# A change to a kernel

A Trainium2 kernel in raw Bass. Each change is traced through the code before it is run; then its result is given, and at the end why.

## The inputs

The reference program's inputs, by name, type and shape:

~~~text
x: float32 [3125, 256]
src: int32 [50000]
dst: int32 [50000]
edge_attr_64: float32 [50000, 64]
edge_weight: float32 [50000]
edge_weight_n2: float32 [50000]
L0_gnn_gamma: float32 [256]
L0_gnn_beta: float32 [256]
L0_gnn_W_in: float32 [256, 256]
L0_gnn_b_in: float32 [256]
L0_gnn_W_out: float32 [256, 256]
L0_gnn_b_out: float32 [256]
L0_gnn_W_x2i: float32 [512, 512]
L0_gnn_b_x2i: float32 [512]
L0_gnn_W_h2h: float32 [256, 512]
L1_gnn_Wl: float32 [3, 256, 256]
L1_gnn_bl: float32 [3, 256]
L1_gnn_Wr: float32 [3, 256, 256]
L1_gnn_We: float32 [3, 256, 64]
L1_gnn_be: float32 [3, 256]
L2_gnn_W_pre: float32 [256, 256]
L2_gnn_b_pre: float32 [256]
L2_gnn_W1: float32 [256, 256]
L2_gnn_b1: float32 [256]
L2_gnn_W2: float32 [256, 256]
L2_gnn_b2: float32 [256]
L2_gnn_W_post: float32 [256, 256]
L2_gnn_b_post: float32 [256]
L3_gnn_W: float32 [256, 256]
L3_gnn_b: float32 [256]
L3_gnn_gamma: float32 [256]
L3_gnn_beta: float32 [256]
~~~

## The kernel

This version passes the check below. Parts that the changes do not touch are left out, as marked.

~~~python
import math
from contextlib import ExitStack
import concourse.bass as bass
from concourse import mybir
F32 = mybir.dt.float32
F16 = mybir.dt.float16
BF16 = mybir.dt.bfloat16
I32 = mybir.dt.int32
U32 = mybir.dt.uint32
ALU = mybir.AluOpType
ACT = mybir.ActivationFunctionType
AX = mybir.AxisListType
P = 125
EPS = 1e-5
WIDE = 4
EC = 8
QUAD = 4
PIECES = 5
SUMS = 5
SC = 10
EXACT = 2048
def places(events):
    return {e: n + 1 for n, e in enumerate(events)}
def build_gnn(nc, x, src, dst, edge_attr, edge_w, edge_w2, gamma0, beta0, W_in, b_in, W_out, b_out, W_x2i, b_x2i,
              W_h2h, Wl, bl, Wr, We, be, W_pre, b_pre, W1, b1, W2, b2, W_post, b_post, W3, b3, gamma3, beta3, out):
    N, D = x.shape
    NT = N // P
    E, EA = edge_attr.shape
    ET = E // P
    CH = ET // EC
    AW = EA + 1
    COLS = WIDE * P
    LAYERS = Wl.shape[0]
    HALVES = D // 128
    RANGES = [(r * WIDE, min(WIDE, NT - r * WIDE)) for r in range(-(-NT // WIDE))]
    NR = len(RANGES)
    ROWS = NT // PIECES
    ZERO, REPEAT = 1000, 6
    SLAB = 128 * ZERO * REPEAT
    CELLS = -(-(N * N + QUAD * P) // SLAB) * SLAB
    in_mat = nc.dram_tensor("in_mat", [CELLS, 2], F32, kind="Internal").ap()
    out_mat = nc.dram_tensor("out_mat", [CELLS, 1], F32, kind="Internal").ap()
    count_mat = nc.dram_tensor("count_mat", [N, N], F16, kind="Internal").ap()
    sum_tab = [nc.dram_tensor(f"sum_tab{q}", [N + P, AW], F32, kind="Internal").ap() for q in range(SUMS)]
    attr_val = nc.dram_tensor("attr_val", [P, ET * AW], F32, kind="Internal").ap()
    sums_T = nc.dram_tensor("sums_T", [AW, N], F32, kind="Internal").ap()
    deg_rows = nc.dram_tensor("deg_rows", [2, N], F32, kind="Internal").ap()
    STEPS = [(0, r, m) for r in range(NR) for m in ("in", "out")] + [(p, r, "count") for p in range(1, 7) for r in range(NR)]
    LAST_OF = {}
    for m, (p, r, _) in enumerate(STEPS):
        LAST_OF[p, r] = m
    EPI = [(p, r) for p in range(7) for r in range(NR)]
    OUTS = {0: ["O"], 1: ["O"], 2: ["O"], 3: ["O", "O2"], 4: ["O"], 5: ["O", "O2"], 6: []}
    TRS = {0: ["T"], 1: ["T"], 2: ["T"], 3: ["T", "T2"], 4: [], 5: ["T2"], 6: []}
    AT = 3
    TR_AT = places(["w%d" % i for i in range(2 * LAYERS + LAYERS)] + [("feat", t) for t in range(NT)]
# ... lines 57 to 59 left out
    OUT_AT = places(["mean", "var"] + [("feat", t) for t in range(NT)]
                    + [(p, r, s, k) for p, r in EPI for s in OUTS[p] for k in range(RANGES[r][1])])
    NORM = [(p, r) for p, r in EPI if p in (0, 3, 5)]
    GATE_AT = places([(p, r, k) for p, r in NORM for k in range(RANGES[r][1])])
    NORM_AT = places(NORM + [("F", t) for t in range(NT)])
    NAT_AT = places([("feat", t) for t in range(NT)]
                    + [(p, r, k) for p, r in EPI if 1 <= p <= 5 for k in range(RANGES[r][1])])
    AGR_AT = places([(p, r) for p, r in EPI if p >= 4])
    LOAD = {}
# ... lines 69 to 77 left out
    ROW_AT = {}
# ... lines 79 to 83 left out
    with ExitStack() as ctx:
        def sb(name, shape, dt=F32):
            return ctx.enter_context(nc.sbuf_tensor(name, shape, dt))
        def sem(name):
            return ctx.enter_context(nc.semaphore(name))
        psum = ctx.enter_context(nc.psum_tensor("psum", [128, 8, 512], F32))
        X = sb("X", [128, NT * D])
        B = [sb(f"B{i}", [128, NT * D]) for i in range(3)]
        ring = sb("ring", [128, 5 * ROWS * COLS])
        agg = sb("agg", [128, 2, 2, COLS])
        xT = sb("xT", [128, 2, COLS])
        rowbuf = sb("rowbuf", [128, 4 * COLS])
        wl0 = sb("wl0", [128, 8 * 512])
        wl1 = sb("wl1", [128, LAYERS * 4 * D])
        wE = sb("wE", [AW, LAYERS * D])
        brow = sb("brow", [6, 2 * D])
        ident = sb("ident", [128, 128])
        ident16 = sb("ident16", [128, 128], F16)
        gate = sb("gate", [128, 2, 512])
        cols = sb("cols", [128, 6, 2])
        small = sb("small", [128, 320])
        nat = lambda t_: t_[0:P, :].rearrange("p (t f) -> p t f", t=NT)
        Xn, Bn = nat(X), [nat(b) for b in B]
        K = 7
# ... lines 108 to 115 left out
        w_pre, w_1, w_2, w_post = (w3(wl0, i * 512, 2, D) for i in range(4))
        w_3 = w3(wl0, 2048, 2, D)
        w_preT = w3(wl0, 2560, 2, D)
        w_fold = w_pre
        w_lT = [w3(wl1, (2 * l) * 512, 2, D) for l in range(LAYERS)]
        w_rT = [w3(wl1, (2 * l + 1) * 512, 2, D) for l in range(LAYERS)]
        bias_row = {"io": 0, "x2i": 1, 0: 2, 1: 3, 2: 4, "post": 5, "fold": 0}
        c_pre, c_1, c_2, c_3, c_gamma, c_beta = (cols[:, i, :] for i in range(6))
        so = [0]
        def tiny(n, parts=P):
            so[0] += n
            return small[0:parts, so[0] - n:so[0]]
        mv = tiny(2 * WIDE).rearrange("p (k c) -> p k c", c=2)
        bn6 = tiny(6 * WIDE).rearrange("p (k c) -> p k c", c=6)
        std, rstd = tiny(WIDE), tiny(WIDE)
# ... lines 131 to 136 left out
        top = tiny(2 * NR)
        low_, most, top1 = tiny(1), tiny(1), tiny(1)
        scale, unscale, power, unused = tiny(1, 128), tiny(1, 128), tiny(1, 128), tiny(1, 128)
        peak, power2 = tiny(2), tiny(2, 128)
        scale0 = tiny(2, 128)
        ROOM = 2.0 ** -max(0, math.ceil(math.log2(2 * E / 65504)))
        flag = tiny(1).bitcast(I32)
        at_sum_now = [tiny(SC).bitcast(U32) for _ in range(2)]
        mv3 = gate[:, 0, 0:4].rearrange("p (h c) -> p h c", c=2)
        std3, scale3, shift3 = gate[:, 0, 4:6], gate[:, 0, 6:8], gate[:, 0, 8:10]
        acc = lambda m: psum[:, 2 * (m % 2):2 * (m % 2) + 2, 0:COLS]
        trp = psum[:, 4:6, 0:512]
        outp = lambda n: psum[0:P, 6 + n % 2, :]
        ro = [0]
        def carve(n):
            ro[0] += n
            return ring[0:P, ro[0] - n:ro[0]]
# ... lines 154 to 195 left out
        def row_slots(m, j):
            r = STEPS[m][1]
            one = 2 * COLS if r < NR - 1 else 2 * RANGES[r][1] * P
            base = LOAD[False, m, j][0] * 2 * ROWS * COLS
            return ring[0:P, base:base + ROWS * one].rearrange("p (t x) -> p t x", t=ROWS)
        def slot(m, j, wide=False):
            p, r, what = STEPS[m]
            s, w = LOAD[wide, m, j][0], RANGES[r][1] * P
            if p and wide:
                a = ring[0:P, s * 2 * ROWS * COLS:s * 2 * ROWS * COLS + 2 * ROWS * w]
                return a.rearrange("p (t n c) -> p t n c", t=ROWS, c=2)
            if p == 0:
                a = row_slots(m, j)
                return a.rearrange("p t (n c) -> p t n c", c=2)[:, :, 0:w] if what == "in" else a[:, :, 0:w]
            base = s * ROWS * COLS
            return ring[0:P, base:base + ROWS * COLS].bitcast(F16)[:, 0:ROWS * w].rearrange("p (t n) -> p t n", t=ROWS)
        def split_slot(m, j):
            p, r, what = STEPS[m]
            w, a = RANGES[r][1] * P, row_slots(m, j)
            if what == "in":
                return a.bitcast(F16).rearrange("p t (n c) -> p t n c", c=4)[:, :, 0:w, 0:2]
            half = a.shape[2] // 2
            return a[:, :, half:half + w].bitcast(F16).rearrange("p t (c n) -> p t n c", c=2)
        names = ("zeros zero_in zero_out edges_in x_in w_in raw_in row_in mask_step masks prep edges_ready bcast cell_T eq_ready "
                 "sums_done vals_ready at_ready eq_step in_done out_sc_done sc_at w2_in link_s tr_done tr_read "
                 "out_done out_read agg_ready piece_used gates gate_used nat_ready agr_ready mv_ready std_ready norm_ready ident16_ready "
                 "ones_ready stat count_copied tab_in deg_step deg_rows_out outT_ready fin_ready y_stored "
                 "zero_sum ocol count_max flag_ready split_hi split_lo scale_ready wE_ready max_ready w_step feat_hi feat_split hi_ready lo_ready scale0_ready peak_ready row_used").split()
        S = {n: sem(n) for n in names}
        row_in = [sem(f"row_in{k}") for k in range(2 * ROWS)]
        count_stored = [sem(f"count_stored{h}") for h in range(2)]
        attr_stored = [sem(f"attr_stored{h}") for h in range(2)]
        attr_in = [sem(f"attr_in{h}") for h in range(2)]
        sc_in = [sem(f"sc_in{h}") for h in range(2)]
# ... lines 230 to 274 left out
        def ahead(work, m, j):
            n = m * PIECES + j
            for k in ([0, 1] if n == 0 else [n + 1]):
                if n < 2 * NR * PIECES and k < 2 * NR * PIECES:
                    work(*divmod(k, PIECES))
        SRC = {1: Xn, 2: Bn[0], 3: Bn[1], 4: Bn[0], 5: Bn[1], 6: Bn[0]}
        block = ctx.enter_context(nc.Block())
        Z_IN, Z_OUT = 2 * CELLS // SLAB, CELLS // SLAB
        @block.sync
        def _(sp):
            for a, b in ((src_i, src), (dst_i, dst), (w_e1, edge_w), (w_e2, edge_w2)):
                sp.dma_start(a, b.rearrange("(p t) -> p t", p=P)).then_inc(S["edges_in"], 16)
            sp.dma_start(Xn, x.rearrange("(t p) f -> p t f", p=P)).then_inc(S["x_in"], 16)
            sp.dma_start(gamma_b, gamma0.unsqueeze(0).to_broadcast([P, D])).then_inc(S["x_in"], 16)
            sp.dma_start(beta_b, beta0.unsqueeze(0).to_broadcast([P, D])).then_inc(S["x_in"], 16)
            for a, w in ((w_io[:, :, 0:D], W_in), (w_io[:, :, D:2 * D], W_out), (w_x2i, W_x2i), (w_h2h, W_h2h)):
                sp.dma_start(a, wv(w)).then_inc(S["w_in"], 16)
            for l in range(LAYERS):
                sp.dma_start(raw_l[:, l], wv(Wl[l])).then_inc(S["raw_in"], 16)
                sp.dma_start(raw_r[:, l], wv(Wr[l])).then_inc(S["raw_in"], 16)
                sp.dma_start(raw_e[:, l], wv(We[l])).then_inc(S["raw_in"], 16)
            r1 = lambda v: v.unsqueeze(0)
            for a, v in ((brow[0:1, 0:D], b_in), (brow[0:1, D:2 * D], b_out), (brow[1:2, :], b_x2i),
                         (brow[2:3, 0:D], bl[0]), (brow[3:4, 0:D], bl[1]), (brow[4:5, 0:D], bl[2]), (brow[5:6, 0:D], b_post)):
                if a.shape[1] == D and v is b_in:
                    sp.wait_ge(S["ones_ready"], 2)
                sp.dma_start(a, r1(v)).then_inc(S["w_in"], 16)
            sp.dma_start(wE[EA:AW, :], be.rearrange("(a l) d -> a (l d)", a=1)).then_inc(S["w_in"], 16)
            def chunk(c, h, first):
                if not first:
                    sp.wait_ge(S["sums_done"], c - 1)
                sp.dma_start(attr[h][:, :, 0:EA], edge_attr_v[:, bass.ds(EC * c, EC), :]).then_inc(attr_in[h], 16)
            sp.wait_ge(S["prep"], 3)
# ... lines 308 to 312 left out
            def load_tables():
                for q in range(SUMS):
                    sp.wait_ge(sc_done[q], 16 * ET // SUMS)
                for q in range(SUMS):
                    sp.dma_start(tab[q], sum_tab[q][0:N, :].rearrange("(t p) a -> p t a", p=P)).then_inc(S["tab_in"], 16)
# ... lines 318 to 370 left out
            def end(wide):
                for t in range(NT):
                    sp.wait_ge(S["norm_ready"], NORM_AT["F", t])
                    sp.dma_start(out[t * P:(t + 1) * P, :], Xn[:, t]).then_inc(S["y_stored"], 16)
                sp.wait_ge(S["y_stored"], 16 * NT)
# ... lines 376 to 391 left out
            def chunk(c, h, first):
                turn = pool.to_reg(c * 5 + 5)
                done = [pool.to_reg(c * (16 * EC) + 16 * k) for k in range(0, EC, QUAD)]
                pool.wait_ge(S["masks"], 3)
                pool.wait_ge(S["at_ready"], turn)
                for quad in range(EC // QUAD):
                    for s, mat, at, v in (("in_done", in_mat, at_in, val_in[h]),
                                          ("out_sc_done", out_mat, at_out, val_out[h].unsqueeze(2))):
                        if quad or h or not first:
                            pool.wait_ge(S["masks"], 3)
                            pool.wait_ge(S[s], done[quad])
                        for k in range(QUAD * quad, QUAD * quad + QUAD):
                            pool.indirect_dma_start(out=mat, out_offset=bass.IndirectOffsetOnAxis(ap=at[h][:, k:k + 1], axis=0),
                                                    in_=v[:, k], in_offset=None, compute_op=ALU.add).then_inc(S[s], 16)
# ... lines 406 to 440 left out
        def _(act):
# ... lines 442 to 466 left out
            def spread(c):
                now = bass.ds(EC * c, EC)
                act.activation(cell_b, cell_in[:, now].unsqueeze(2).to_broadcast([P, EC, P]), ACT.Copy).then_inc(S["bcast"], 1)
                act.activation(dst_b, dst_f[:, now].unsqueeze(2).to_broadcast([P, EC, P]), ACT.Copy).then_inc(S["bcast"], 1)
            def chunk(c, h, first, last=False):
                if not last:
                    act.wait_ge(S["cell_T"], c + 1)
                    spread(c + 1)
                act.wait_ge(S["sums_done"], c + 1)
                if not first:
                    act.wait_ge(attr_stored[h], (c - h) * 8)
                act.activation(val_attr[h].rearrange("p (b k n) -> p b k n", b=2, k=4), sum_attr, ACT.Copy).then_inc(S["vals_ready"], 1)
                act.wait_ge(S["vals_ready"], c + 1)
                act.dma_start(attr_val[:, bass.ds(c * (EC * AW), EC * AW)], val_attr[h]).then_inc(attr_stored[h], 16)
# ... lines 481 to 497 left out
                def landed_(i_):
                    act.wait_ge(row_in[(n % 2) * ROWS + i_], 16 * (n // 2 + 1))
                def count(i_):
                    landed_(i_)
                    act.activation(count_s[:, q % 2, i_, 0:w], slot(m, j)[:, i_, :, 0], ACT.Copy).then_inc(S["count_copied"], 1)
# ... lines 503 to 514 left out
            def piece(m, j, wide):
                ahead(high_parts, m, j)
            def evac_T(p, r, s, to, col=None):
                w = RANGES[r][1] * P
                act.wait_ge(S["tr_done"], TR_AT[p, r, s])
                if col is None:
                    act.activation(to[:, :, 0:w], trp[:, :, 0:w], ACT.Copy).then_inc(S["tr_read"], 1)
                else:
                    act.activation(to[:, 0, 0:w], trp[:, 0, 0:w], ACT.Identity, bias=col[:, 0:1])
                    act.activation(to[:, 1, 0:w], trp[:, 1, 0:w], ACT.Identity, bias=col[:, 1:2]).then_inc(S["tr_read"], 1)
            def stage(p, r, s, wide):
# ... lines 526 to 542 left out
                if s == "O" and p <= 5:
                    for k in range(nt):
# ... lines 545 to 551 left out
                        if p == 0:
                            act.activation(gate[0:P, k % 2, 0:D], o[:, 0:D], ACT.Sigmoid)
                            act.activation(gate[0:P, k % 2, D:2 * D], o[:, D:2 * D], ACT.Tanh).then_inc(S["gates"], 1)
                        elif p in (3, 5):
                            act.activation(gate[0:P, k % 2, 0:D], o[:, 0:D], ACT.Relu if p == 3 else ACT.Copy).then_inc(S["gates"], 1)
                        elif p in (1, 2):
                            act.activation(Bn[p - 1][:, t0 + k], o[:, 0:D], ACT.Relu).then_inc(S["nat_ready"], 1)
                        else:
                            act.activation(Bn[1][:, t0 + k], o[:, 0:D], ACT.Copy, scale=dinv[:, t0 + k:t0 + k + 1]).then_inc(S["nat_ready"], 1)
                if s == "N" and p in (0, 3, 5):
                    act.wait_ge(S["mv_ready"], NORM_AT[p, r])
# ... lines 563 to 565 left out
                if s == "O2" and p in (3, 5):
                    for k in range(nt):
                        n = OUT_AT[p, r, "O2", k]
                        act.wait_ge(S["out_done"], n)
                        act.activation(Bn[0][:, t0 + k], outp(n)[:, 0:D], ACT.Copy, scale=dinv[:, t0 + k:t0 + k + 1]).then_inc(S["nat_ready"], 1)
            def degrees():
                for r, (t0, nt) in enumerate(RANGES):
                    act.wait_ge(S["tr_done"], TR_AT["sums", r])
                    act.activation(sumsT_s[:, t0 * P:(t0 + nt) * P], trp[0:AW, r % 2, 0:nt * P], ACT.Copy).then_inc(S["tr_read"], 1)
                act.wait_ge(S["deg_step"], SUMS)
                act.activation(root, deg, ACT.Sqrt, bias=1.0).then_inc(S["stat"], 1)
            def begin(p, wide):
                if p == 2:
                    act.wait_ge(S["tr_done"], TR_AT["W_pre"])
                    act.activation(w_preT, trp[:, :, 0:D], ACT.Copy).then_inc(S["tr_read"], 1)
                    act.wait_ge(S["tr_done"], TR_AT["fold"])
                    act.activation(brow[0:1, 0:D], trp[0:1, 0, D:2 * D], ACT.Copy)
                    act.activation(w_fold, trp[:, :, 0:D], ACT.Copy).then_inc(S["tr_read"], 1)
                if wide:
                    return
                if p == 1:
                    act.wait_ge(S["norm_ready"], NORM_AT[0, NR - 1])
                else:
                    act.wait_ge(S["nat_ready"], NAT_AT[p - 1, NR - 1, RANGES[-1][1] - 1])
                act.wait_ge(S["scale_ready"], p)
                act.wait_ge(S["piece_used"], (7 * (p - 1) + 14) * PIECES)
                for j in range(PIECES):
                    now = slice(j * ROWS, (j + 1) * ROWS)
                    act.activation(parts[:, 0, now], SRC[p][:, now], ACT.Copy, scale=scale[0:P, :]).then_inc(S["split_hi"], 1)
            def end(wide):
                finish_layer3()
            def finish_layer3():
                act.wait_ge(S["fin_ready"], 1)
                act.activation(std3, mv3[:, :, 1], ACT.Sqrt, bias=eps).then_inc(S["fin_ready"], 1)
                act.wait_ge(S["fin_ready"], 3)
                for r, (t0, nt) in enumerate(RANGES):
                    for hh in range(2):
                        v = outT[:, hh, t0 * P:(t0 + nt) * P]
                        last = act.activation(v, v, ACT.Relu, bias=shift3[:, hh:hh + 1], scale=scale3[:, hh:hh + 1])
                    last.then_inc(S["outT_ready"], 1)
                for r, (t0, nt) in enumerate(RANGES):
                    act.wait_ge(S["mv_ready"], len(NORM) + r + 1)
                    act.activation(std[:, 0:nt], mv[:, 0:nt, 1], ACT.Sqrt, bias=eps[0:P, :]).then_inc(S["std_ready"], 1)
            for q in range(SUMS):
                half = (N + P) * AW // P // 2
                act.dma_start(sum_tab[q].rearrange("(p a) b -> p (a b)", p=P).rearrange("p (k a) -> p k a", k=2),
                              zero_block[0:P, 0:half].unsqueeze(1).to_broadcast([P, 2, half])).then_inc(S["zero_sum"], 16)
            act.wait_ge(S["scale0_ready"], 1)
            for n in range(2 * PIECES):
                if n >= 2:
                    act.wait_ge(S["feat_split"], n - 1)
                b, g = divmod(n, PIECES)
                act.activation(hi_tmp[n % 2], Bn[b][:, g * ROWS:(g + 1) * ROWS], ACT.Copy, scale=scale0[0:P, 0:1]).then_inc(S["feat_hi"], 1)
            run_schedule(act, piece, stage, degrees=degrees, begin=begin, end=end)
        @block.tensor
        def _(pe):
# ... lines 622 to 624 left out
            for i_ in range(2 * LAYERS):
# ... lines 626 to 628 left out
                for k in range(2):
                    for o in range(2):
                        last = pe.transpose(trp[:, i_ % 2, k * D + o * 128:k * D + (o + 1) * 128], raw[:, o, k * 128:(k + 1) * 128], ident[:, :])
                last.then_inc(S["tr_done"], 1)
            for l in range(LAYERS):
                pe.wait_ge(S["tr_read"], 2 * LAYERS + l - 1)
                for o in range(2):
                    last = pe.transpose(trp[0:EA, l % 2, o * 128:(o + 1) * 128], raw_e[:, l, o, :], ident[:, :])
                last.then_inc(S["tr_done"], 1)
            pe.wait_ge(S["ones_ready"], 1)
            pe.wait_ge(S["x_in"], 48)
            for t in range(NT):
                last = pe.matmul(outp(0)[:, 0:D], ones, Xn[:, t], start=t == 0, stop=t == NT - 1)
            last.then_inc(S["out_done"], 1)
            pe.wait_ge(S["ones_ready"], 3)
            for t in range(NT):
                last = pe.matmul(outp(1)[:, 0:D], ones, Bn[1][:, t], start=t == 0, stop=t == NT - 1)
            last.then_inc(S["out_done"], 1)
            pe.wait_ge(S["stat"], 3)
            pe.wait_ge(S["w_in"], 16 * 12)
            for t in range(NT + 1):
                if t < NT:
                    if t < 2:
                        pe.wait_ge(S["tr_read"], 3 * LAYERS)
                    else:
                        pe.wait_ge(S["tr_read"], TR_AT["feat", t - 2])
                    for hh in range(2):
                        last = pe.transpose(trp[:, t % 2, hh * P:(hh + 1) * P], Bn[2][:, t, hh * 128:(hh + 1) * 128], ident[0:P, 0:P])
                    last.then_inc(S["tr_done"], 1)
                if t:
                    u = t - 1
                    pe.wait_ge(S["tr_read"], TR_AT["feat", u])
                    if u >= 2:
                        pe.wait_ge(S["out_read"], u - 1)
                    for hh in range(2):
                        pe.matmul(outp(u), hT(u)[:, hh], w_io[:, hh], start=hh == 0, stop=False)
                    pe.matmul(outp(u), ident[0:6, 0:1].to_broadcast([6, P]), brow[:, :], start=False, stop=True).then_inc(S["out_done"], 1)
            pe.wait_ge(S["out_read"], NT)
            def chunk(c, h, first):
                pe.wait_ge(S["bcast"], c * 2 + 2)
                if h or not first:
                    pe.wait_ge(S["eq_ready"], c)
                    pe.wait_ge(S["eq_step"], c * K)
                for k in range(EC):
                    pe.transpose(cellT[:, k // 4, k % 4], cell_b[:, k], ident[0:P, 0:P])
                for k in range(EC):
                    last = pe.transpose(dstT[:, k // 4, k % 4], dst_b[:, k], ident[0:P, 0:P])
                last.then_inc(S["cell_T"], 1)
                if not first:
                    pe.wait_ge(S["at_ready"], (c - 1) * 5)
                for a in range(EC):
                    q = a // QUAD * QUAD
                    if a == q:
                        pe.wait_ge(S["eq_step"], c * K + 1 + a // QUAD)
                    for b in range(q, q + QUAD):
                        n = 10 if b < a else 9
                        pe.matmul(sum_w[h][:, a, 0:n], same_cell[:, b, a - q], weights[:, bass.ds(EC * c + b, 1), 0:n],
                                  start=(a == 0 and b == 0), stop=False, skip_group_check=True)
                pe.wait_ge(S["eq_ready"], c + 1)
                pe.wait_ge(attr_in[h], (c + (2 - h)) * 8)
                if h or not first:
                    pe.wait_ge(S["vals_ready"], c)
                for k in range(EC):
                    pe.matmul(sum_attr[:, k // 4, k % 4], same_dst[:, k], attr[h][:, k], start=(k % 4 == 0), stop=True, skip_group_check=True)
                pe.wait_ge(S["eq_step"], c * K + 4)
                for k in range(EC):
                    pe.matmul(sum_w[h][:, k, 9:10], before_cell[:, k], weights[:, 0, 0:1], start=False, stop=True, skip_group_check=True)
                    last = pe.matmul(n_dst[h][:, k:k + 1], before_dst[:, k], weights[:, 0, 0:1], start=False, stop=True, skip_group_check=True)
                last.then_inc(S["sums_done"], 1)
# ... lines 698 to 766 left out
            def transposes(p, r, s, from_):
                t0, nt = RANGES[r]
                pe.wait_ge(S["tr_read"], TR_AT[p, r, s] - 1)
                for hh in range(2):
                    for k in range(nt):
                        last = pe.transpose(trp[:, hh, k * P:(k + 1) * P], from_[:, t0 + k, hh * 128:(hh + 1) * 128], ident[0:P, 0:P])
                last.then_inc(S["tr_done"], 1)
            def stage(p, r, s, wide):
# ... lines 775 to 782 left out
                if s in OUTS[p]:
# ... lines 784 to 811 left out
                    for k in range(nt):
                        n = OUT_AT[p, r, s, k]
                        wait_out(n)
                        o = outp(n)[:, 0:n_out]
                        for q, (a, wt) in enumerate(ops):
                            last = pe.matmul(o, a[:, k * P:(k + 1) * P], wt, start=q == 0, stop=bias is None and q == len(ops) - 1)
                        if bias is not None:
                            b = bias_row[bias]
                            last = pe.matmul(o, ident[0:6, b:b + 1].to_broadcast([6, P]), brow[:, 0:n_out], start=False, stop=True)
                        last.then_inc(S["out_done"], 1)
            readers = {}
            for (p_, r_, s_, k_) in [e for e in OUT_AT if isinstance(e, tuple) and len(e) == 4]:
                n_ = OUT_AT[p_, r_, s_, k_]
                readers[n_] = ("gates", GATE_AT[p_, r_, k_]) if s_ == "O" and p_ in (0, 3, 5) else ("nat_ready", NAT_AT[p_, r_, k_])
            def wait_out(n):
                if n - 2 in readers:
                    s_, v_ = readers[n - 2]
                    pe.wait_ge(S[s_], v_)
            def degrees():
                for r, (t0, nt) in enumerate(RANGES):
# ... lines 832 to 834 left out
                    for k in range(nt):
                        last = pe.transpose(trp[0:AW, r % 2, k * P:(k + 1) * P], tab[0][:, t0 + k], ident[0:P, 0:P])
                    last.then_inc(S["tr_done"], 1)
                pe.wait_ge(S["deg_step"], SUMS + 3)
                pe.wait_ge(S["tr_read"], TR_AT["sums", NR - 1])
                pe.transpose(trp[0:NT, 0, 0:P], inv_deg, ident[0:P, 0:P])
                pe.transpose(trp[0:NT, 1, 0:P], dinv, ident[0:P, 0:P]).then_inc(S["tr_done"], 1)
                pe.wait_ge(S["tr_read"], TR_AT["deg"])
                pe.wait_ge(S["deg_step"], SUMS + 4)
                pe.transpose(trp[0:1, 0, 0:P], top1, ident[0:P, 0:P]).then_inc(S["tr_done"], 1)
            def begin(p, wide):
                if p == 1:
                    return
                if p == 2:
                    pe.wait_ge(S["tr_read"], TR_AT["W_pre"] - 1)
                    pe.wait_ge(S["w2_in"], 16 * 5)
                    pe.wait_ge(S["ocol"], 16 * 6)
                    for a in range(2):
                        for b in range(2):
                            last = pe.transpose(trp[:, b, a * 128:(a + 1) * 128], w_pre[:, a, b * 128:(b + 1) * 128], ident[:, :])
                    last.then_inc(S["tr_done"], 1)
                    pe.wait_ge(S["tr_read"], TR_AT["W_pre"])
                    for a in range(2):
                        for b in range(2):
                            pe.matmul(trp[:, a, 0:D], w_preT[:, b, a * 128:(a + 1) * 128], w_1[:, b], start=b == 0, stop=b == 1)
                    for b in range(2):
                        last = pe.matmul(trp[0:1, 0, D:2 * D], c_pre[:, b:b + 1], w_1[:, b], start=b == 0, stop=b == 1)
                    last.then_inc(S["tr_done"], 1)
                pe.wait_ge(S["tr_read"], TR_AT["M", p, 0] - 1)
                pe.wait_ge(S["max_ready"], p - 1)
                pe.transpose(trp[0:1, 0, 0:P], top1, ident[0:P, 0:P]).then_inc(S["tr_done"], 1)
                pe.wait_ge(S["tr_read"], TR_AT["M", p, 0])
                pe.matmul(trp[:, 1, 0:1], ident[0:1, 0:1].to_broadcast([1, 128]), most[0:1, :], start=True, stop=True).then_inc(S["tr_done"], 1)
            def end(wide):
                finish_layer3()
            def finish_layer3():
                for t in range(NT):
                    r = t // WIDE
                    pe.wait_ge(S["outT_ready"], r + 1)
                    if t < 2:
                        pe.wait_ge(S["tr_read"], TR_AT["F", 0] - 1)
                    else:
                        pe.wait_ge(S["gate_used"], len(GATE_AT) + t - 1)
                    for hh in range(2):
                        last = pe.transpose(trp[0:P, t % 2, hh * 128:(hh + 1) * 128], outT[:, hh, t * P:(t + 1) * P], ident[:, :])
                    last.then_inc(S["tr_done"], 1)
            run_schedule(pe, piece, stage, degrees=degrees, begin=begin, end=end)
        @block.vector
        def _(dve):
            links = [0]
            def link(ins):
                links[0] += 1
                ins.then_inc(S["link_s"], 1)
                dve.wait_ge(S["link_s"], links[0])
            dve.memset(zero_block, 0.0).then_inc(S["zeros"], 1)
            dve.memset(ones, 1.0).then_inc(S["ones_ready"], 1)
            dve.memset(eps, EPS)
            dve.memset(brow[:, :], 0.0).then_inc(S["ones_ready"], 1)
            dve.memset(weights, 0.0).then_inc(S["w_step"], 1)
            dve.wait_ge(S["w_step"], 1)
# ... lines 895 to 906 left out
            for part in range(3):
                for w_e, col in ((w_e1, 3 + part), (w_e2, 6 + part)):
                    dve.tensor_copy(weights[:, :, col], w_e).then_inc(S["w_step"], 1)
                dve.wait_ge(S["w_step"], step + 2)
                if part < 2:
                    for w_e, col in ((w_e1, 3 + part), (w_e2, 6 + part)):
                        dve.tensor_tensor(w_e, w_e, weights[:, :, col], ALU.subtract).then_inc(S["w_step"], 1)
                    dve.wait_ge(S["w_step"], step + 4)
                step += 4
            dve.wait_ge(S["prep"], 5)
            dve.scalar_tensor_tensor(out=cell_in, in0=src_f, scalar=float(N), in1=dst_f, op0=ALU.mult, op1=ALU.add).then_inc(S["prep"], 1)
            dve.scalar_tensor_tensor(out=cell_out, in0=dst_f, scalar=float(N), in1=src_f, op0=ALU.mult, op1=ALU.add).then_inc(S["prep"], 1)
            dve.wait_ge(S["prep"], 7)
            dve.wait_ge(S["masks"], 3)
            for d, k, base in ((dump_in, cell_in, N * N), (dump_out, cell_out, N * N), (dump_dst, dst_f, N)):
                dve.tensor_scalar(d, k, -1.0, float(base), ALU.mult, ALU.add).then_inc(S["prep"], 1)
            dve.wait_ge(S["prep"], 10)
            for d in (dump_in, dump_out):
                for q in range(QUAD):
                    dq = d.rearrange("p (t q) -> p t q", q=QUAD)[:, :, q]
                    dve.tensor_scalar(dq, dq, own, float(P * q), ALU.add, ALU.add).then_inc(S["prep"], 1)
            dve.tensor_scalar(dump_dst, dump_dst, own, None, ALU.add).then_inc(S["prep"], 1)
            dve.wait_ge(S["prep"], 11 + 2 * QUAD)
            over = lambda v: v.unsqueeze(1).to_broadcast([P, NT, D])
            dve.wait_ge(S["out_done"], 1)
            link(dve.tensor_scalar(mean_b, outp(0)[:, 0:D], 1.0 / N, None, ALU.mult))
            link(dve.tensor_tensor(Bn[2], Xn, over(mean_b), ALU.subtract))
            dve.wait_ge(S["tr_done"], 3 * LAYERS)
            dve.tensor_tensor(Bn[1], Bn[2], Bn[2], ALU.mult).then_inc(S["ones_ready"], 1)
            dve.wait_ge(S["out_done"], 2)
            dve.tensor_scalar(var_b, outp(1)[:, 0:D], 1.0 / N, None, ALU.mult).then_inc(S["stat"], 1)
            dve.wait_ge(S["stat"], 2)
            link(dve.reciprocal(mean_b, var_b))
            link(dve.tensor_tensor(mean_b, mean_b, gamma_b, ALU.mult))
            link(dve.tensor_tensor(Bn[2], Bn[2], over(mean_b), ALU.mult))
            dve.tensor_tensor(Bn[2], Bn[2], over(beta_b), ALU.add).then_inc(S["stat"], 1)
            dve.wait_ge(S["stat"], 3)
            def feature_peaks(g):
                dve.wait_ge(S["nat_ready"], NAT_AT["feat", (g + 1) * ROWS - 1])
                dve.wait_ge(S["out_read"], (g + 1) * ROWS)
                for b in range(2):
                    v = Bn[b][:, g * ROWS:(g + 1) * ROWS]
                    dve.tensor_reduce(peaks_f[:, 0, g, b:b + 1], v, AX.XY, ALU.max)
                    last = dve.tensor_reduce(peaks_f[:, 1, g, b:b + 1], v, AX.XY, ALU.min)
                link(last)
# ... lines 952 to 954 left out
            def chunk(c, h, first):
                now = bass.ds(EC * c, EC)
                dve.wait_ge(S["cell_T"], c + 1)
                if h or not first:
                    dve.wait_ge(S["sums_done"], c)
                for q in range(EC // QUAD):
                    own_cell = cell_in[:, bass.ds(EC * c + QUAD * q, QUAD)].unsqueeze(2).unsqueeze(3).to_broadcast([P, QUAD, QUAD, P])
                    dve.tensor_tensor(same_cell[:, QUAD * q:QUAD * q + QUAD], cellT[:, q].unsqueeze(1).to_broadcast([P, QUAD, QUAD, P]),
                                      own_cell, ALU.is_equal).then_inc(S["eq_step"], 1)
                dve.tensor_tensor(same_dst.rearrange("p (b k) n -> p b k n", b=2), dstT,
                                  dst_f[:, now].rearrange("p (b k) -> p b k", b=2).unsqueeze(3).to_broadcast([P, 2, 4, P]),
                                  ALU.is_equal).then_inc(S["eq_ready"], 1)
                dve.wait_ge(S["eq_step"], c * K + 2)
                own_tile = same_cell.rearrange("p (q k) j n -> p q (k j) n", q=2)[:, :, 0:QUAD * QUAD:QUAD + 1]
                dve.tensor_tensor(before_cell.rearrange("p (q k) n -> p q k n", q=2), own_tile,
                                  upper.unsqueeze(1).unsqueeze(1).to_broadcast([P, 2, QUAD, P]), ALU.mult).then_inc(S["eq_step"], 1)
                dve.wait_ge(S["eq_ready"], c + 1)
                dve.tensor_tensor(before_dst, same_dst, upper.unsqueeze(1).to_broadcast([P, EC, P]), ALU.mult).then_inc(S["eq_step"], 1)
                dve.wait_ge(S["sums_done"], c + 1)
                n_cell = sum_w[h][:, :, 9]
                dve.scalar_tensor_tensor(out=go_in, in0=n_cell, scalar=1.0, in1=dump_in[:, now], op0=ALU.min, op1=ALU.mult).then_inc(S["eq_step"], 1)
                dve.scalar_tensor_tensor(out=go_out, in0=n_cell, scalar=1.0, in1=dump_out[:, now], op0=ALU.min, op1=ALU.mult).then_inc(S["eq_step"], 1)
                dve.scalar_tensor_tensor(out=go_dst, in0=n_dst[h], scalar=1.0, in1=dump_dst[:, now], op0=ALU.min, op1=ALU.mult).then_inc(S["eq_step"], 1)
                if not first:
                    dve.wait_ge(S["in_done"], (c - 1) * (16 * EC))
                    dve.wait_ge(S["out_sc_done"], (c - 1) * (16 * EC))
                dve.tensor_reduce(val_in[h], sum_w[h][:, :, 0:6].rearrange("p k (c i) -> p k c i", i=3), AX.X, ALU.add).then_inc(S["at_ready"], 1)
                dve.tensor_reduce(val_out[h], sum_w[h][:, :, 6:9], AX.X, ALU.add).then_inc(S["at_ready"], 1)
                dve.wait_ge(S["eq_step"], c * K + 7)
                dve.tensor_tensor(at_in[h], go_in, cell_in[:, now], ALU.add).then_inc(S["at_ready"], 1)
                dve.tensor_tensor(at_out[h], go_out, cell_out[:, now], ALU.add).then_inc(S["at_ready"], 1)
                dve.tensor_tensor(at_sum[:, now], go_dst, dst_f[:, now], ALU.add).then_inc(S["at_ready"], 1)
                dve.wait_ge(S["at_ready"], c * 5 + 5)
# ... lines 988 to 995 left out
            dve.tensor_reduce(peak[:, 1:2], st6_all[0:P, 4 * PIECES:4 * PIECES + 4], AX.X, ALU.max).then_inc(S["peak_ready"], 1)
            dve.wait_ge(S["tr_done"], TR_AT["peak"])
            dve.tensor_reduce(power2[0:1, :], trp[0:1, 0:2, 0:P], AX.X, ALU.max).then_inc(S["tr_read"], 1)
            dve.wait_ge(S["tr_done"], TR_AT["peak2"])
            dve.tensor_scalar(power2, trp[:, 0, 0:2], 2.0 ** -60, 2.0 ** 60, ALU.max, ALU.min).then_inc(S["tr_read"], 1)
# ... lines 1001 to 1006 left out
            dve.sem_inc(S["scale0_ready"], 1)
# ... lines 1008 to 1013 left out
                dve.tensor_copy(halves[b][:, now, :, 0], hi_tmp[n % 2]).then_inc(S["feat_split"], 1)
            def low_parts(m, j):
                what = STEPS[m][2]
                values = slot(m, j)[:, :, :, 1] if what == "in" else slot(m, j)
                parts_ = split_slot(m, j)
                for i_ in range(ROWS):
                    dve.wait_ge(S["hi_ready"], m * NT + j * ROWS + i_ + 1)
                    dve.scalar_tensor_tensor(out=parts_[:, i_, :, 1], in0=values[:, i_], scalar=scale0[0:P, 1:2], in1=parts_[:, i_, :, 0],
                                             op0=ALU.mult, op1=ALU.subtract).then_inc(S["lo_ready"], 1)
# ... lines 1023 to 1080 left out
            def degrees():
                dve.wait_ge(S["tab_in"], 16 * SUMS)
                for q in range(1, SUMS):
                    dve.tensor_tensor(tab[0], tab[0], tab[q], ALU.add).then_inc(S["deg_step"], 1)
                    dve.wait_ge(S["deg_step"], q)
                dve.tensor_copy(deg, tab[0][:, :, EA]).then_inc(S["deg_step"], 1)
# ... lines 1087 to 1091 left out
                dve.reciprocal(dinv, root).then_inc(S["deg_step"], 1)
                dve.wait_ge(S["tr_done"], TR_AT["deg"])
                dve.tensor_copy(degT_s[:, :, 0:P], trp[0:NT, 0:2, 0:P]).then_inc(S["tr_read"], 1)
                dve.tensor_reduce(top1, top_count, AX.X, ALU.max).then_inc(S["deg_step"], 1)
                dve.wait_ge(S["tr_done"], TR_AT["most"])
                link(dve.tensor_reduce(most[0:1, :], trp[0:1, 0, 0:P], AX.X, ALU.max))
                dve.tensor_copy(flag[0:1, :], most[0:1, :]).then_inc(S["flag_ready"], 1)
                dve.sem_inc(S["tr_read"], 1)
            def piece(m, j, wide):
                p, r, what = STEPS[m]
                ahead(low_parts, m, j)
                if what == "in":
                    q = (m // 2) * PIECES + j
                    dve.wait_ge(S["count_copied"], (q + 1) * ROWS)
                    dve.tensor_reduce(top_count[:, q:q + 1], count_s[:, q % 2, :, 0:RANGES[r][1] * P], AX.XY, ALU.max).then_inc(S["count_max"], 1)
            def begin(p, wide):
                if p > 1:
                    dve.tensor_reduce(top1, top, AX.X, ALU.max).then_inc(S["max_ready"], 1)
                    dve.wait_ge(S["tr_done"], TR_AT["M", p, 0])
                    dve.tensor_reduce(most[0:1, :], trp[0:1, 0, 0:P], AX.X, ALU.max).then_inc(S["tr_read"], 1)
                    dve.wait_ge(S["tr_done"], TR_AT["M", p, 1])
                    dve.tensor_scalar(power, trp[:, 1, 0:1], 2.0 ** -60, 2.0 ** 60, ALU.max, ALU.min).then_inc(S["tr_read"], 1)
                    dve.wait_ge(S["tr_read"], TR_AT["M", p, 1])
                    bits = power.bitcast(I32)
                    link(dve.tensor_scalar(bits, bits, 0x7F800000, None, ALU.bitwise_and))
                    inv = (unused if wide else scale)
                    link(dve.tensor_scalar(inv.bitcast(I32), bits, -1.0, float(254 << 23), ALU.mult, ALU.add))
                    link(dve.tensor_scalar(inv, inv, 2.0 ** 14, None, ALU.mult))
                    dve.tensor_scalar(unused if wide else unscale, power, 2.0 ** -14, None, ALU.mult).then_inc(S["scale_ready"], 1)
                elif wide:
                    dve.memset(scale, 1.0)
                    dve.memset(unscale, 1.0).then_inc(S["scale_ready"], 1)
                else:
                    dve.memset(scale, 1024.0)
                    dve.memset(unscale, 1.0 / 1024.0).then_inc(S["scale_ready"], 1)
                dve.wait_ge(S["scale_ready"], p)
                if p <= LAYERS:
                    dve.tensor_scalar(wE_s, wE[:, (p - 1) * D:p * D], scale[0:AW, :], None, ALU.mult).then_inc(S["wE_ready"], 1)
                if wide:
                    return
                for j in range(PIECES):
                    now = slice(j * ROWS, (j + 1) * ROWS)
                    f2 = lambda v: v.rearrange("p t f -> p (t f)")
                    dve.wait_ge(S["split_hi"], (p - 1) * PIECES + j + 1)
                    dve.scalar_tensor_tensor(out=f2(parts[:, 1, now]), in0=f2(SRC[p][:, now]), scalar=scale[0:P, :], in1=f2(parts[:, 0, now]),
                                             op0=ALU.mult, op1=ALU.subtract).then_inc(S["split_lo"], 1)
            def finish_layer3():
                for hh in range(2):
# ... lines 1140 to 1160 left out
            def begin_(p, wide):
                if p == 1:
                    if at_branch[0] is None:
                        at_branch[0] = links[0]
                    links[0] = at_branch[0]
                begin(p, wide)
            run_schedule(dve, piece, stage, finish, degrees, begin_, lambda wide: finish_layer3())
_INS = ['x', 'src', 'dst', 'edge_attr_64', 'edge_weight', 'edge_weight_n2', 'L0_gnn_gamma', 'L0_gnn_beta', 'L0_gnn_W_in',
# ... lines 1169 to 1171 left out
def kernel(**inputs):
# ... lines 1173 to 1178 left out
    for name in _INS:
        a = _np.ascontiguousarray(inputs[name])
        arrays[f"in_{name}"] = a
        args.append(nc.dram_tensor(f"in_{name}", a.shape, _mybir.dt.from_np(a.dtype), kind="ExternalInput").ap())
    out = nc.dram_tensor("out_0", arrays["in_x"].shape, F32, kind="ExternalOutput").ap()
# ... lines 1184 to 1187 left out
~~~

## The check

Each version is built for the chip and then run in the instruction-level simulator with its race detector on. The run must end, and the outputs must be finite and agree with the reference within bounds. A version can fail by a data race, a semaphore race, a deadlock, NaN or inf, wrong values, a read of memory that it has not written, or a refusal by the build. The simulator fills memory that was never written with NaN and refuses most reads of bytes that still belong to an earlier tile.

## Change 1, to the kernel above

~~~diff
--- before.py
+++ after.py
@@ -96,7 +96,7 @@
         wl0 = sb("wl0", [128, 8 * 512])
         wl1 = sb("wl1", [128, LAYERS * 4 * D])
         wE = sb("wE", [AW, LAYERS * D])
-        brow = sb("brow", [6, 2 * D])
+        brow = sb("brow", [96, 2 * D])
         ident = sb("ident", [128, 128])
         ident16 = sb("ident16", [128, 128], F16)
         gate = sb("gate", [128, 2, 512])
@@ -121,6 +121,7 @@
         w_rT = [w3(wl1, (2 * l + 1) * 512, 2, D) for l in range(LAYERS)]
         bias_row = {"io": 0, "x2i": 1, 0: 2, 1: 3, 2: 4, "post": 5, "fold": 0}
         c_pre, c_1, c_2, c_3, c_gamma, c_beta = (cols[:, i, :] for i in range(6))
+        bias16 = brow[:, :].bitcast(BF16)[:, 0:2 * D]
         so = [0]
         def tiny(n, parts=P):
             so[0] += n
@@ -140,6 +141,7 @@
         peak, power2 = tiny(2), tiny(2, 128)
         scale0 = tiny(2, 128)
         ROOM = 2.0 ** -max(0, math.ceil(math.log2(2 * E / 65504)))
+        pick = tiny(3, 96).bitcast(BF16)
         flag = tiny(1).bitcast(I32)
         at_sum_now = [tiny(SC).bitcast(U32) for _ in range(2)]
         mv3 = gate[:, 0, 0:4].rearrange("p (h c) -> p h c", c=2)
@@ -220,7 +222,7 @@
                  "sums_done vals_ready at_ready eq_step in_done out_sc_done sc_at w2_in link_s tr_done tr_read "
                  "out_done out_read agg_ready piece_used gates gate_used nat_ready agr_ready mv_ready std_ready norm_ready ident16_ready "
                  "ones_ready stat count_copied tab_in deg_step deg_rows_out outT_ready fin_ready y_stored "
-                 "zero_sum ocol count_max flag_ready split_hi split_lo scale_ready wE_ready max_ready w_step feat_hi feat_split hi_ready lo_ready scale0_ready peak_ready row_used").split()
+                 "zero_sum ocol count_max flag_ready split_hi split_lo scale_ready wE_ready max_ready w_step feat_hi feat_split hi_ready lo_ready scale0_ready peak_ready row_used bias_ready").split()
         S = {n: sem(n) for n in names}
         row_in = [sem(f"row_in{k}") for k in range(2 * ROWS)]
         count_stored = [sem(f"count_stored{h}") for h in range(2)]
@@ -294,11 +296,12 @@
                 sp.dma_start(raw_r[:, l], wv(Wr[l])).then_inc(S["raw_in"], 16)
                 sp.dma_start(raw_e[:, l], wv(We[l])).then_inc(S["raw_in"], 16)
             r1 = lambda v: v.unsqueeze(0)
-            for a, v in ((brow[0:1, 0:D], b_in), (brow[0:1, D:2 * D], b_out), (brow[1:2, :], b_x2i),
-                         (brow[2:3, 0:D], bl[0]), (brow[3:4, 0:D], bl[1]), (brow[4:5, 0:D], bl[2]), (brow[5:6, 0:D], b_post)):
-                if a.shape[1] == D and v is b_in:
-                    sp.wait_ge(S["ones_ready"], 2)
-                sp.dma_start(a, r1(v)).then_inc(S["w_in"], 16)
+            sp.wait_ge(S["ones_ready"], 2)
+            for q in (0, 32, 64):
+                row = lambda b: brow[q + b:q + b + 1, 0:D]
+                for a, v in ((row(0), b_in), (brow[q:q + 1, D:2 * D], b_out), (brow[q + 1:q + 2, :], b_x2i),
+                             (row(2), bl[0]), (row(3), bl[1]), (row(4), bl[2]), (row(5), b_post)):
+                    sp.dma_start(a, r1(v)).then_inc(S["w_in"], 16)
             sp.dma_start(wE[EA:AW, :], be.rearrange("(a l) d -> a (l d)", a=1)).then_inc(S["w_in"], 16)
             def chunk(c, h, first):
                 if not first:
@@ -579,7 +582,6 @@
                     act.wait_ge(S["tr_done"], TR_AT["W_pre"])
                     act.activation(w_preT, trp[:, :, 0:D], ACT.Copy).then_inc(S["tr_read"], 1)
                     act.wait_ge(S["tr_done"], TR_AT["fold"])
-                    act.activation(brow[0:1, 0:D], trp[0:1, 0, D:2 * D], ACT.Copy)
                     act.activation(w_fold, trp[:, :, 0:D], ACT.Copy).then_inc(S["tr_read"], 1)
                 if wide:
                     return
@@ -645,7 +647,8 @@
                 last = pe.matmul(outp(1)[:, 0:D], ones, Bn[1][:, t], start=t == 0, stop=t == NT - 1)
             last.then_inc(S["out_done"], 1)
             pe.wait_ge(S["stat"], 3)
-            pe.wait_ge(S["w_in"], 16 * 12)
+            pe.wait_ge(S["w_in"], 16 * 26)
+            pe.wait_ge(S["bias_ready"], 1)
             for t in range(NT + 1):
                 if t < NT:
                     if t < 2:
@@ -662,7 +665,7 @@
                         pe.wait_ge(S["out_read"], u - 1)
                     for hh in range(2):
                         pe.matmul(outp(u), hT(u)[:, hh], w_io[:, hh], start=hh == 0, stop=False)
-                    pe.matmul(outp(u), ident[0:6, 0:1].to_broadcast([6, P]), brow[:, :], start=False, stop=True).then_inc(S["out_done"], 1)
+                    pe.matmul(outp(u), pick[:, 0:1].to_broadcast([96, P]), bias16[:, :], start=False, stop=True).then_inc(S["out_done"], 1)
             pe.wait_ge(S["out_read"], NT)
             def chunk(c, h, first):
                 pe.wait_ge(S["bcast"], c * 2 + 2)
@@ -817,7 +820,7 @@
                             last = pe.matmul(o, a[:, k * P:(k + 1) * P], wt, start=q == 0, stop=bias is None and q == len(ops) - 1)
                         if bias is not None:
                             b = bias_row[bias]
-                            last = pe.matmul(o, ident[0:6, b:b + 1].to_broadcast([6, P]), brow[:, 0:n_out], start=False, stop=True)
+                            last = pe.matmul(o, pick[:, b:b + 1].to_broadcast([96, P]), bias16[:, 0:n_out], start=False, stop=True)
                         last.then_inc(S["out_done"], 1)
             readers = {}
             for (p_, r_, s_, k_) in [e for e in OUT_AT if isinstance(e, tuple) and len(e) == 4]:
@@ -858,8 +861,9 @@
                         for b in range(2):
                             pe.matmul(trp[:, a, 0:D], w_preT[:, b, a * 128:(a + 1) * 128], w_1[:, b], start=b == 0, stop=b == 1)
                     for b in range(2):
-                        last = pe.matmul(trp[0:1, 0, D:2 * D], c_pre[:, b:b + 1], w_1[:, b], start=b == 0, stop=b == 1)
+                        last = pe.matmul(trp[0:96, 0, D:2 * D], c_pre[:, b:b + 1].to_broadcast([128, 96]), w_1[:, b], start=b == 0, stop=b == 1)
                     last.then_inc(S["tr_done"], 1)
+                    pe.wait_ge(S["bias_ready"], 2)
                 pe.wait_ge(S["tr_read"], TR_AT["M", p, 0] - 1)
                 pe.wait_ge(S["max_ready"], p - 1)
                 pe.transpose(trp[0:1, 0, 0:P], top1, ident[0:P, 0:P]).then_inc(S["tr_done"], 1)
@@ -927,6 +931,18 @@
                     dve.tensor_scalar(dq, dq, own, float(P * q), ALU.add, ALU.add).then_inc(S["prep"], 1)
             dve.tensor_scalar(dump_dst, dump_dst, own, None, ALU.add).then_inc(S["prep"], 1)
             dve.wait_ge(S["prep"], 11 + 2 * QUAD)
+            dve.wait_ge(S["w_in"], 16 * 26)
+            part16 = [B[0][0:96, k * D:(k + 1) * D].bitcast(BF16) for k in range(3)]
+            rest, pick_f = B[0][0:96, 3 * D:5 * D], B[0][0:96, 5 * D:5 * D + 6]
+            link(dve.tensor_copy(part16[0], brow[:, :]))
+            link(dve.tensor_tensor(rest, brow[:, :], part16[0], ALU.subtract))
+            link(dve.tensor_copy(part16[1], rest))
+            link(dve.tensor_tensor(rest, rest, part16[1], ALU.subtract))
+            link(dve.tensor_copy(part16[2], rest))
+            for k in range(3):
+                dve.tensor_copy(bias16[32 * k:32 * k + 32, :], part16[k][32 * k:32 * k + 32, :])
+            link(dve.tensor_tensor(pick_f, ident[0:96, 0:6], ident[0:96, 32:38], ALU.add))
+            dve.tensor_tensor(pick, pick_f, ident[0:96, 64:70], ALU.add).then_inc(S["bias_ready"], 1)
             over = lambda v: v.unsqueeze(1).to_broadcast([P, NT, D])
             dve.wait_ge(S["out_done"], 1)
             link(dve.tensor_scalar(mean_b, outp(0)[:, 0:D], 1.0 / N, None, ALU.mult))
@@ -1105,6 +1121,18 @@
                     dve.wait_ge(S["count_copied"], (q + 1) * ROWS)
                     dve.tensor_reduce(top_count[:, q:q + 1], count_s[:, q % 2, :, 0:RANGES[r][1] * P], AX.XY, ALU.max).then_inc(S["count_max"], 1)
             def begin(p, wide):
+                if p == 2:
+                    v, rest2 = trp[0:96, 0, D:2 * D], gate[0:96, 1, D:2 * D]
+                    a16 = [gate[0:96, 1, k * 128:(k + 1) * 128].bitcast(BF16) for k in range(2)]
+                    dve.wait_ge(S["tr_done"], TR_AT["fold"])
+                    dve.wait_ge(S["tr_read"], TR_AT["fold"])
+                    link(dve.tensor_copy(a16[0], v))
+                    link(dve.tensor_tensor(rest2, v, a16[0], ALU.subtract))
+                    link(dve.tensor_copy(a16[1], rest2))
+                    link(dve.tensor_tensor(rest2, rest2, a16[1], ALU.subtract))
+                    dve.tensor_copy(bias16[0:1, 0:D], a16[0][0:1, :])
+                    dve.tensor_copy(bias16[32:33, 0:D], a16[1][32:33, :])
+                    dve.tensor_copy(bias16[64:65, 0:D], rest2[64:65, :]).then_inc(S["bias_ready"], 1)
                 if p > 1:
                     dve.tensor_reduce(top1, top, AX.X, ALU.max).then_inc(S["max_ready"], 1)
                     dve.wait_ge(S["tr_done"], TR_AT["M", p, 0])
~~~

### Trace

**Step 1. Hunks in order.**
- `brow` grows from 6 to 96 partitions with the same row of 2*D fp32.
- `bias16` views the first half of each `brow` row as 2*D bf16.
- `pick = tiny(3, 96).bitcast(BF16)` is [96, 6] in `small`.
- A semaphore `bias_ready` is added.
- SP loads the seven biases three times, at partitions 0, 32 and 64, on `w_in`.
- ACT loses its copy of `trp[0:1, 0, D:2 * D]` into `brow[0:1, 0:D]`.
- PE waits for `w_in` 16*26 and `bias_ready` 1. Both bias matmuls use `pick` and `bias16`.
- The fold matmul writes `trp[0:96, 0, D:2 * D]` (bank 4), and PE then waits for `bias_ready` 2.
- DVE splits `brow` into three bf16 parts, with scratch in `B[0]`, and builds `pick`.
- DVE `begin(2)` splits the folded bias, with scratch in `gate[:, 1]`.

**Step 2. Space.** The wl0 view of 512 elements over two halves gives D = 256. A tile reserves its bytes on every partition, so `brow` costs 2048 bytes as before. `small` gains 3 of its 320 columns; some `tiny` calls are left out, so that total cannot be formed. The printed ones use far fewer than 320.

**Step 3. The count of `w_in`.** Four weight DMAs, 3*7 = 21 bias DMAs and one for `wE` make 26. The old count was 4+7+1 = 12, which agrees with the old constant. PE and DVE both wait for the whole 416, so partial counts of several DMAs cannot satisfy the wait.

**Step 4. Can SP and DVE block each other?** SP waits for `ones_ready` 2. DVE gives it at `dve.memset(brow[:, :], 0.0)`, near its start and long before its `w_in` wait. SP's later waits come after the issue of all 26. The memset covers 96 rows, so rows 6..31, 38..63 and 70..95 are zero, not NaN. Each load lands after the memset. `row` is called inside the same trip that sets `q`, so it takes the right value.

**Step 5. The split.** `part16[k]` is `B[0]` columns kD..(k+1)D, 512 bf16, the same width as `brow[:, :]`. `rest` is 3D..5D, 512 fp32, and `pick_f` is 6 columns from 5D. None overlap. Each dependent step is wrapped in `link`, which waits for completion; this matters because the Trainium skill's Vector engine page warns that the DRAIN does not make a same-engine read-after-write safe. hi, mid and lo together hold 24 bits of significand, so their sum reproduces the fp32 bias closely.

Does writing `bias16` destroy `brow` before it is read? The last read of `brow` is the first subtraction, which is linked. The copies read only `part16`. Input and output of each start at the same partition: 0, 32 or 64. These three copies carry no increment; `bias_ready` comes from a later DVE instruction. ACT and DVE queues are strict FIFO, and the three outputs are disjoint from what the following adds touch, so the final completion follows theirs. That closes.

**Step 6. `pick`.** Row p, column j of `ident[0:96, 0:6]` is 1 at p = j; columns 32:38 give p = 32+j; columns 64:70 give p = 64+j. For j = 5 the ones are at rows 5, 37 and 69, exactly the three `b_post` rows. `pick_f` is linked before `pick` reads it. DVE waited for `masks` 3 earlier; the line that writes `ident` is left out, so that producer is not traced.

**Step 7. Is `B[0]` free at this point?** The next printed writes of `Bn[0]` are the features, made from `outp(u)`. PE reaches those matmuls only after `bias_ready` 1, which follows the last scratch read. Earlier contents: the views `raw_l`, `gamma_b`, `mean_b` and `zero_block` are defined in lines left out. The wait `tr_done` 3*LAYERS stands before the write of `Bn[1]`, which places raw weights there. Nothing printed places live data in `B[0]`. This remains the main uncertainty.

**Step 8. The bias matmul.** Stationary [96, 125] bf16 with step 0, moving [96, up to 512] bf16, output `outp(u)` fp32 of at most one bank. `start=False` adds to what the fp32 matmuls of the group wrote, with has_written set. Both operands start at partition 0 and have the same dtype. The product is 1.0 * hi + 1.0 * mid + 1.0 * lo; the other rows multiply finite values by 0. The shape and alignment are legal, bf16 needing only 2 bytes.

**Step 9. The fold matmul.** `c_pre[:, b:b + 1].to_broadcast([128, 96])` gives M = 96, output partitions 0..95, columns 256..511 of bank 4. Its b = 0 start clears the bits of bank 4 on three quadrants. The group on `trp[:, 0, 0:D]` has already finished both its matmuls, and its data stays. b = 1 then accumulates. All 96 rows hold the same folded bias, so rows 0, 32 and 64 are all valid.

**Step 10. Bank 4 readers.** ACT reads `trp[:, :, 0:D]` and increments `tr_read`. DVE waits for `tr_done` fold and then `tr_read` fold, so ACT and DVE do not share the bank in time. The next PE write there is the transpose of `top1` into `trp[0:1, 0, 0:P]`. Does ACT's increment alone release it while DVE reads? `pe.wait_ge(S["bias_ready"], 2)` stands before it, so it is held until the last DVE copy.

**Step 11. A cycle?** DVE gives `max_ready` only after its new block, and PE asks for `max_ready` only after the fold and `bias_ready` 2. The fold needs W_pre read by ACT, `w2_in` and `ocol`, none from the new block. ACT's fold read needs only `tr_done`. The order fold, ACT read, DVE split, `bias_ready` 2, `max_ready` has no cycle.

**Step 12. The second split.** `a16[0]` and `a16[1]` are `gate` columns 0..127 and 128..255, each 256 bf16; `rest2` is 256..511. The four steps that feed later ones are linked. `v` is the only PSUM input of its subtraction. Copies go 0 to 0, 32 to 32, 64 to 64, the last rounding fp32 to bf16. The columns 0:D match what `"fold": 0` reads.

**Step 13. Races on `bias16` and `gate`.** Could PE still read `bias16` row 0 for p = 1? Fold follows those matmuls on PE, matmuls complete in program order, and DVE waited for fold. Later matmuls stand behind `bias_ready` 2. `gate[:, 1]` is next written by ACT at p = 3, after `out_done` from such a matmul. Its p = 0 contents were consumed before. `run_schedule` and `finish` are partly left out.

**Step 14. `link` across the branches.** `begin_` resets `links[0]` at p = 1 in each branch, and the four new links of p = 2 come after, counted alike in both. The initial ones come before the branch. The counts agree.

**Step 15. Weighing.** No printed line yields a fault. The riskiest new access is DVE's read of bank 4 against PE's transpose of `top1`, closed by `pe.wait_ge(S["bias_ready"], 2)`. The residue is what hidden views may share with `B[0]`. The forecast is a pass.

Verdict before the run: it passes the check (chance of passing: 80 in 100).

### Result

The version passed the check.

## Why change 1 passed

A near version failed with a data race:

~~~text
PsumBankConflict: PSUM bank conflict (core 0): Activation READ(psum) and the earlier DVE READ(psum) both use PSUM bank 4, partitions 0-31, and nothing orders them: the earlier instruction is DVE instruction #1388 and engine Activation is only synchronized with DVE instructions through #1381.
Prior Instruction I-21053 : DVE TensorCopy wait:S[tr_done]>=61 out=[dt.bfloat16@gate_set+1024:[[2048, 96], [1, 256]]] in=[dt.float32@psum_set+2304:[[4096, 96], [1, 256]]]  update:S[link_s]++1
[cut]
~~~

From that version to this one:

~~~diff
--- before.py
+++ after.py
@@ -1126,4 +1126,5 @@
                     a16 = [gate[0:96, 1, k * 128:(k + 1) * 128].bitcast(BF16) for k in range(2)]
                     dve.wait_ge(S["tr_done"], TR_AT["fold"])
+                    dve.wait_ge(S["tr_read"], TR_AT["fold"])
                     link(dve.tensor_copy(a16[0], v))
                     link(dve.tensor_tensor(rest2, v, a16[0], ALU.subtract))
~~~

The weakest place is bank 4 after the fold. PE's increment for `TR_AT["fold"]` releases two engines. ACT copies `trp[:, :, 0:D]` into `w_fold`, and DVE reads `v`, which is `trp[0:96, 0, D:2 * D]`. The columns differ, but the bank and partitions 0-95 are shared.

In the passing version `dve.wait_ge(S["tr_read"], TR_AT["fold"])` makes DVE wait for the increment on ACT's `w_fold` copy.

The near version lacks that line. Its message shows DVE I-21053 waiting only on `S[tr_done]>=61` and reading `psum_set+2304`: 2304 - 4*512 = 256, so bank 4, column D. The other party is an Activation read of bank 4, partitions 0-31, likely the `w_fold` copy, since the message prints only the DVE instruction.

The rule comes from the message and from the Trainium skill's PSUM page, which agree: two engines on one bank and quadrant need an order, reads against reads and disjoint columns included. PE's next write to the bank is held by `pe.wait_ge(S["bias_ready"], 2)`. Removing that wait was not run.

The trace in hindsight. The forecast was right. Step 10 decided it: it names the `tr_done` wait followed by the `tr_read` wait and concludes that ACT and DVE do not share the bank in time, which is the pair the near version left unordered. The counts hold: 4+21+1 = 26 increments on `w_in`, four new links in `begin`, and `b_post` ones at rows 5, 37 and 69. Step 7 left open what hidden views share with `B[0]`; the passing run shows no conflict there in the simulator and settles nothing about the chip. Step 6 left the writer of `ident` untraced, and step 13 relied on partly omitted `run_schedule` and `finish`.

To carry over. When a change gives a second engine a read of a PSUM bank that another engine already reads after the same PE increment, check for a wait between the two readers, even if their columns are disjoint.
